# A change to a kernel

A Trainium2 kernel in raw Bass. Each change is traced through the code before it is run; then its result is given, and at the end why.

## The inputs

From the reference program:

~~~python
kernel_name = 'mk_conv_seq_d4_conv_nchw128_e1eb27'
~~~

The reference program's inputs, by name, type and shape:

~~~text
x: float32 [4, 128, 64, 64]
L0_conv_q_w: float32 [128, 128]
L0_conv_q_b: float32 [128]
L0_conv_v_w: float32 [128, 128]
L0_conv_v_b: float32 [128]
L0_conv_lw1_w: float32 [32, 128]
L0_conv_lw1_b: float32 [32]
L0_conv_lw2_w: float32 [1, 32]
L0_conv_lw2_b: float32 [1]
L0_conv_bw1_w: float32 [32, 128]
L0_conv_bw1_b: float32 [32]
L0_conv_bw2_w: float32 [1, 32]
L0_conv_bw2_b: float32 [1]
L0_conv_lin_w: float32 [128, 128, 3, 3]
L0_conv_lin_b: float32 [128]
L1_conv_W_in: float32 [128, 256]
L1_conv_K_conv: float32 [128, 1, 3, 3]
L1_conv_b_conv: float32 [128]
L1_conv_gamma: float32 [128]
L1_conv_beta: float32 [128]
L1_conv_W_dt: float32 [128, 136]
L1_conv_b_dt: float32 [136]
L1_conv_W_dtr: float32 [8, 128]
L1_conv_b_dtr: float32 [128]
L1_conv_A_log: float32 [128, 64]
L1_conv_D_param: float32 [128]
L1_conv_W_out: float32 [128, 128]
L2_conv_Wf: float32 [1, 128]
L2_conv_bf: float32 [1]
L2_conv_Wg: float32 [1, 128]
L2_conv_bg: float32 [1]
L2_conv_Wh: float32 [128, 128]
L2_conv_bh: float32 [128]
L3_conv_Win: float32 [512, 128]
L3_conv_conv_w: float32 [256, 1, 4]
L3_conv_conv_b: float32 [256]
L3_conv_Wx: float32 [40, 256]
L3_conv_Wdt: float32 [256, 8]
L3_conv_bdt: float32 [256]
L3_conv_A_log: float32 [256, 16]
L3_conv_D: float32 [256]
L3_conv_Wout: float32 [128, 256]
L3_conv_gn_w: float32 [128]
L3_conv_gn_b: float32 [128]
~~~

## The kernel

This version passes the check below. Parts that the changes do not touch are left out, as marked.

~~~python
from contextlib import ExitStack
import numpy as _np
import concourse.bass as bass
from concourse import mybir
F32 = mybir.dt.float32
BF16 = mybir.dt.bfloat16
ALU = mybir.AluOpType
ACT = mybir.ActivationFunctionType
AX = mybir.AxisListType
B, C, H, W = 4, 128, 64, 64
N = H * W
T = N // 128
BANK = 512
# ... lines 14 to 16 left out
    at, out = 0, {}
# ... lines 18 to 21 left out
MID = C // 4
# ... lines 23 to 25 left out
def sparse_attention_layer(nc, x, w, weights_in, first_in, rest_in):
    CH = 1024
# ... lines 28 to 37 left out
    with ctx:
        sb = lambda name, shape, dt=F32: ctx.enter_context(nc.sbuf_tensor("l0_" + name, shape, dt))
        sem = lambda name: ctx.enter_context(nc.semaphore("l0_" + name))
        wt = lambda name: w[:, L0_AT[name]]
        ident, ones = wt("ident"), wt("ones")
# ... lines 43 to 66 left out
        ps = ctx.enter_context(nc.psum_tensor("l0_ps", [128, 8, BANK], F32))
# ... lines 68 to 92 left out
        def _(pe):
# ... lines 94 to 99 left out
            with pe.Fori(0, B) as b:
# ... lines 101 to 126 left out
                for t in range(T):
                    p, at = t // 4 % 2, t // 8 * BANK + t % 4 * 128
                    own = slice(2 * MID * p, 2 * MID * (p + 1))
# ... lines 130 to 202 left out
        def _(act):
# ... lines 204 to 207 left out
            with act.Fori(0, B) as b:
# ... lines 209 to 220 left out
                def step(new, old, older, h):
# ... lines 222 to 231 left out
                    def copy(g):
                        act.wait_ge([even_mm, odd_mm][g % 2], (b * T + old) * (G // 2) + g // 2 + 1 + TURNED_CREDIT)
                        act.wait_ge(av_mm, (b * T + old) * G + g - 1 + AV_CREDIT)
                        nc.scalar.activation(attnT[:, g % 2, :], ps[:, 4 + g % 2, :],
                                             ACT.Copy).then_inc([even_out, odd_out][g % 2], 1)
# ... lines 237 to 242 left out
                    def out():
                        act.wait_ge(av_mm, (b * T + older) * G + G + AV_CREDIT)
                        nc.scalar.activation(y[:, ds(older * 2 + 1, 2), 1:W + 1],
                                             ps[:, 6 + h, 0:128].rearrange("p (a c) -> p a c", a=2),
                                             ACT.Copy).then_inc(o_out, 1)
# ... lines 248 to 379 left out
PARTS = 3
SEL = 32
# ... lines 382 to 386 left out
def scan_layer(nc, x, w, sel, weights_in, conv_weights):
    CH = 1024
    NC = N // CH
    NCH = B * NC
    PAIRS = S1 // 2
    BLK = CH // 128
    HS, DS, CS, XS = 4, 4, 5, 4
    ctx = ExitStack()
    with ctx:
        sb = lambda name, shape, dt=F32: ctx.enter_context(nc.sbuf_tensor("l1_" + name, shape, dt))
        sem = lambda name: ctx.enter_context(nc.semaphore("l1_" + name))
        wt = lambda name: w[:, L1_AT[name]]
        ident = wt("ident")
        half = lambda j: slice(j * BANK, (j + 1) * BANK)
# ... lines 401 to 403 left out
        hc = sb("hc", [128, CS, CH])
        decay = sb("decay", [128, DS, CH])
        xt = sb("xt", [128, XS, BANK])
        u = sb("u", [128, 2, CH])
        delta = sb("delta", [128, 2, CH])
        du = sb("du", [128, 2, CH])
        duT = sb("duT", [128, 2, BLK, 128])
# ... lines 411 to 427 left out
        ps = ctx.enter_context(nc.psum_tensor("l1_ps", [128, 8, BANK], F32))
        flat = lambda a: ps[:, a:a + 2, :].rearrange("p a b -> p (a b)")
        even_in, odd_in, y_sum = flat(0), flat(2), flat(4)
# ... lines 431 to 442 left out
        delta_ready = sem("delta_ready"); du_ready = sem("du_ready"); duT_mm = sem("duT_mm"); duT_out = sem("duT_out")
        conv_mm = sem("conv_mm"); silu_out = sem("silu_out"); g_out = sem("g_out")
        b_mm = sem("b_mm"); inp_done = sem("inp_done"); xt_ready = sem("xt_ready"); xt_mm = sem("xt_mm")
        decay_ready = sem("decay_ready"); scan_done = sem("scan_done"); kept = sem("kept")
        c_in = [sem(f"c_in_{i}") for i in range(CS)]
        hc_done = sem("hc_done"); sum_mm = sem("sum_mm"); y_out = sem("y_out"); yg_ready = sem("yg_ready")
        out_mm = sem("out_mm"); residual_done = sem("residual_done")
        def at_least(engine, signal, count):
            if count > 0:
                engine.wait_ge(signal, count)
# ... lines 453 to 458 left out
        def _(sp):
# ... lines 460 to 462 left out
            def load_row(K, q):
# ... lines 464 to 467 left out
                sp.dma_start(hc[:, unit % CS, :], rows_dram[unit:unit + 1, :].broadcast_to([128, CH]))\
                    .then_inc(c_in[unit % CS], 16)
# ... lines 470 to 477 left out
        def _(pe):
# ... lines 479 to 508 left out
            def prep_c(K, p, j):
# ... lines 510 to 513 left out
                nc.tensor.matmul(prep_ps[0:S1, :], wt("c_w"), u[:, p, half(j)], start=True, stop=True).then_inc(bc_mm, 1)
# ... lines 515 to 529 left out
            def prep_duT(K, p, j):
# ... lines 531 to 534 left out
                else:
                    pe.wait_ge(duT_out, 2 * K + 1)
# ... lines 537 to 555 left out
            def project(K, j):
# ... lines 557 to 561 left out
                elif K + 2 == NCH:
                    pe.wait_ge(duT_out, 2 * NCH)
                else:
                    pe.wait_ge(residual_done, 2 * K)
                nc.tensor.matmul(prep_ps, wt("out_w"), yg[:, half(j)], start=True, stop=True).then_inc(out_mm, 1)
            def broadcast_B(P, p):
                k = P % PAIRS
                if k == 0:
                    pe.wait_ge(stack_ready, P // PAIRS + 1)
# ... lines 571 to 583 left out
            def add_state(unit):
                K, q = divmod(unit, S1)
                if q == 0:
                    at_least(pe, y_out, K)
                pe.wait_ge(hc_done, unit + 1)
                for j in range(2):
                    ins = nc.tensor.matmul(y_sum[:, half(j)], ident, hc[:, unit % CS, half(j)], start=q == 0,
                                           stop=q == S1 - 1)
                ins.then_inc(sum_mm, 1)
# ... lines 593 to 648 left out
        def _(act):
            def u_copy(K, p, j):
# ... lines 651 to 653 left out
                nc.scalar.activation(u[:, p, half(j)], prep_ps, ACT.Identity).then_inc(u_out, 1)
            def roots(K):
# ... lines 656 to 658 left out
                nc.scalar.activation(root[:], root[:], ACT.Exp, scale=-0.5).then_inc(root_ready, 1)
# ... lines 660 to 688 left out
            def soft_exp(K, p):
# ... lines 690 to 693 left out
                nc.scalar.activation(z1[:], z1[:], ACT.Exp, scale=-1.0).then_inc(exp_ln, 1)
# ... lines 695 to 701 left out
            def duT_copy(K, p, j):
                act.wait_ge(duT_mm, 2 * K + j + 1)
                nc.scalar.activation(duT[:, p, 4 * j:4 * j + 4, :].rearrange("p t d -> p (t d)"), prep_ps,
                                     ACT.Identity).then_inc(duT_out, 1)
            def silu(K, j):
# ... lines 707 to 709 left out
                nc.scalar.activation(cg[:, half(j)], conv_ps, ACT.Silu, bias=wt("conv_b")).then_inc(silu_out, 1)
                nc.scalar.preload_act_table_set("natural_log_exp_and_others")
            def decays(unit, p):
                K, q = divmod(unit, S1)
                if q == 0:
                    act.wait_ge(delta_ready, K + 1)
                at_least(act, scan_done, unit - DS + 1)
                nc.scalar.activation(decay[:, unit % DS, :], delta[:, p, :], ACT.Exp,
                                     scale=wt("A")[:, q:q + 1]).then_inc(decay_ready, 1)
            def odd_input(P, p):
                K, k = divmod(P, PAIRS)
                if k == 0:
                    act.wait_ge(duT_out, 2 * K + 2)
                    act.wait_ge(bt_ready, K + 1)
                for hf in range(2):
                    at_least(act, xt_mm, 2 * P + hf - XS + 1)
                    for t in range(4):
                        blk = 4 * hf + t
                        ins = nc.scalar.activation(xt[:, (2 * P + hf) % XS, t * 128:(t + 1) * 128], duT[:, p, blk, :],
# ... lines 729 to 732 left out
            nc.scalar.activation(wt("A"), wt("A"), ACT.Exp).then_inc(A_ready, 1)
# ... lines 734 to 755 left out
            for K in range(NCH):
                p = K % 2
                for k in range(PAIRS):
                    P = K * PAIRS + k
                    if P + 1 < NCH * PAIRS:
                        own = p if k + 1 < PAIRS else 1 - p
                        decays(2 * P + 2, own)
                        odd_input(P + 1, own)
                        decays(2 * P + 3, own)
# ... lines 765 to 793 left out
        def _(pool):
            def squares(K, p):
                pool.wait_ge(u_out, 2 * K + 2)
                at_least(pool, delta_ready, K)
                nc.gpsimd.tensor_tensor(usq[:], u[:, p, :], u[:, p, :], ALU.mult).then_inc(squared, 1)
            def split_rest(K):
                pool.wait_ge(part_ready, 2 * K + 1)
                own = rest[0:PARTS * SEL, :]
                nc.gpsimd.tensor_tensor(own, own, part[:], ALU.subtract).then_inc(rest_ready, 1)
# ... lines 803 to 806 left out
            def soft_max(K, p):
                pool.wait_ge(exp_ln, 3 * K + 3)
                nc.gpsimd.tensor_tensor(delta[:, p, :], delta[:, p, :], z2[:], ALU.add).then_inc(low_ready, 1)
# ... lines 810 to 812 left out
            def soft_sum(K, p):
                pool.wait_ge(low_ready, 2 * K + 2)
                nc.gpsimd.tensor_tensor(delta[:, p, :], delta[:, p, :], z3[:], ALU.add).then_inc(delta_ready, 1)
            def input_rate(K, p):
                pool.wait_ge(delta_ready, K + 1)
                pool.wait_ge(u_ready, 2 * K + 2)
                nc.gpsimd.tensor_tensor(du[:, p, :], delta[:, p, :], u[:, p, :], ALU.mult).then_inc(du_ready, 1)
            def add_conv(K):
                pool.wait_ge(g_out, 2 * K + 2)
                pool.wait_ge(y_out, K + 1)
                nc.gpsimd.tensor_tensor(yg[:], yg[:], cg[:], ALU.add).then_inc(yg_ready, 1)
            def product(unit):
                pool.wait_ge(c_in[unit % CS], 16 * (unit // CS) + 16)
                pool.wait_ge(scan_done, unit + 1)
                nc.gpsimd.tensor_tensor(hc[:, unit % CS, :], h[:, unit % HS, :], hc[:, unit % CS, :],
                                        ALU.mult).then_inc(hc_done, 1)
# ... lines 829 to 835 left out
            for K in range(NCH):
                p = K % 2
                for k in range(PAIRS):
                    P = K * PAIRS + k
# ... lines 840 to 860 left out
        def _(dve):
# ... lines 862 to 873 left out
            def scale_u(K, p, j):
                dve.wait_ge(rstd_mm, 2 * K + j + 1)
                part_u = u[:, p, half(j)]
# ... lines 877 to 883 left out
            def gate_conv(K, j):
                dve.wait_ge(silu_out, 2 * K + j + 1)
                part_g = cg[:, half(j)]
                nc.vector.scalar_tensor_tensor(out=part_g, in0=conv_ps, scalar=wt("conv_b"), in1=part_g, op0=ALU.add,
                                               op1=ALU.mult).then_inc(g_out, 1)
            def add_y(K, p):
                dve.wait_ge(sum_mm, (K + 1) * S1)
                at_least(dve, out_mm, 2 * K)
                nc.vector.scalar_tensor_tensor(out=yg[:], in0=u[:, p, :], scalar=wt("D"), in1=y_sum, op0=ALU.mult,
                                               op1=ALU.add).then_inc(y_out, 1)
            def residual(K, j):
                dve.wait_ge(out_mm, 2 * K + j + 1)
                own = x[:, K * CH + j * BANK:K * CH + (j + 1) * BANK]
                nc.vector.tensor_tensor(own, own, prep_ps, ALU.add).then_inc(residual_done, 1)
            def even_input(P, p):
                if P % PAIRS == 0:
                    dve.wait_ge(du_ready, P // PAIRS + 1)
                dve.wait_ge(b_mm, P + 1)
                nc.vector.tensor_tensor(even_in, du[:, p, :], even_in, ALU.mult).then_inc(inp_done, 1)
            def scan(P, odd):
                unit = 2 * P + odd
                K, q = divmod(unit, S1)
                if odd:
# ... lines 907 to 910 left out
                dve.wait_ge(decay_ready, unit + 1)
                at_least(dve, hc_done, unit - HS + 1)
                before = carry[:, q:q + 1] if K % NC else zero[:]
                nc.vector.tensor_tensor_scan(h[:, unit % HS, :], decay[:, unit % DS, :], odd_in if odd else even_in,
# ... lines 915 to 927 left out
            nc.vector.tensor_scalar(wt("A"), wt("A"), -1.0, None, ALU.mult).then_inc(setup, 1)
# ... lines 929 to 937 left out
            for K in range(NCH):
                p = K % 2
                for k in range(PAIRS):
                    P = K * PAIRS + k
# ... lines 942 to 945 left out
                    if P + 1 < NCH * PAIRS:
                        even_input(P + 1, p if k + 1 < PAIRS else 1 - p)
# ... lines 948 to 970 left out
def rank_one_attention_layer(nc, x, w, weights_in, x_dram):
    BANK_ORDER = [*range(1, NB), 0]
    ctx = ExitStack()
    with ctx:
        sb = lambda name, shape, dt=F32: ctx.enter_context(nc.sbuf_tensor("l2_" + name, shape, dt))
        sem = lambda name: ctx.enter_context(nc.semaphore("l2_" + name))
# ... lines 977 to 991 left out
        ps = ctx.enter_context(nc.psum_tensor("l2_ps", [128, 8, BANK], F32))
# ... lines 993 to 995 left out
        exp_ready = sem("exp_ready"); hs_ready = sem("hs_ready"); tile_mm = sem("tile_mm"); sum_mm = sem("sum_mm")
# ... lines 997 to 999 left out
        def _(sp):
            for b in range(B):
                for j in range(0, NB, 2):
                    sp.wait_ge(bank_free, NB + b * NB + j + 2)
                    at = slice(b * N + j * BANK, b * N + (j + 2) * BANK)
# ... lines 1005 to 1007 left out
        def _(pe):
            pe.sem_inc(tile_mm, 2)
            pe.wait_ge(weights_in, 16)
            with pe.Fori(0, B) as b:
# ... lines 1012 to 1022 left out
                for n, j in enumerate(BANK_ORDER):
# ... lines 1024 to 1030 left out
                def tile(t, s, start=False, stop=False):
                    pe.wait_ge(hs_ready, b * T + t + 1)
                    for j in range(NB):
                        ins = nc.tensor.matmul(ps[:, j, :], hs[:, s, :], E[:, s, j * BANK:(j + 1) * BANK], start=start,
                                               stop=stop)
                        if stop:
                            ins.then_inc(sum_mm, 1)
# ... lines 1038 to 1044 left out
                pe.wait_ge(sum_mm, b * NB + NB)
                pe.sem_inc(tile_mm, 1)
        @block.scalar
        def _(act):
            act.wait_ge(weights_in, 16)
            with act.Fori(0, B) as b:
                for n, j in enumerate(BANK_ORDER):
# ... lines 1052 to 1055 left out
                with act.Fori(0, T - 1, 2) as t:
                    for s in range(2):
                        act.wait_ge(tile_mm, b * T + t + s + 1)
                        nc.scalar.activation(E[:, s, :], g[:], ACT.Exp, scale=f[:, ds(t + s, 1)],
# ... lines 1060 to 1062 left out
        def _(dve):
            dve.sem_inc(bank_free, NB)
            dve.wait_ge(weights_in, 16)
            with dve.Fori(0, B) as b:
                nc.vector.tensor_copy(xb[:], x[:, ds(b * N, N)]).then_inc(xb_ready, 1)
                for n, j in enumerate(BANK_ORDER):
# ... lines 1069 to 1085 left out
                for n, j in enumerate(BANK_ORDER):
# ... lines 1087 to 1097 left out
                for j in range(NB):
                    dve.wait_ge(sum_mm, b * NB + j + 1)
# ... lines 1100 to 1103 left out
TI = DI // 128
S3 = 16
# ... lines 1106 to 1110 left out
C_AT = ODD_AT + S3 // 2
L3_WEIGHTS = [("u_w", DI), ("z_w", DI), ("bc_w", TI * 128), ("dtr_w", DI), ("out_w", DI), ("ident", C),
              ("A", TI * S3), ("conv_b", TI), ("dtr_b", TI), ("D", TI), ("gn_w", 1), ("gn_b", 1),
              ("group_mean", C), ("below_top", 2), ("minus_one", 1)]
L3_AT, L3_WIDTH = columns(L3_WEIGHTS)
def two_way_scan_layer(nc, x_dram, w, w3, conv3, sel, weights_in, retired, out):
    L = B * N
    CH = 1024
    NCH = L // CH
    NK = 2 * NCH
    NS = NK * TI
    PAIRS = S3 // 2
    BLK = CH // 128
    HS, DS, CS, XS = 4, 4, 5, 4
    ctx = ExitStack()
    with ctx:
        sb = lambda name, shape, dt=F32: ctx.enter_context(nc.sbuf_tensor("l3_" + name, shape, dt))
        sem = lambda name: ctx.enter_context(nc.semaphore("l3_" + name))
        rows_dram = nc.dram_tensor("l3_rows_dram", [NK * S3, CH], F32, kind="Internal").ap()
# ... lines 1130 to 1132 left out
        ident = wt("ident")
        col = lambda name, i, n=1: w[:, L3_AT[name].start + i:L3_AT[name].start + i + n]
        half = lambda j: slice(j * BANK, (j + 1) * BANK)
        taps = sb("taps", [128, K3, DI])
        ring = sb("ring", [128, (HS + DS + CS) * CH])
        slots = lambda at, n: ring[:, at * CH:(at + n) * CH].rearrange("p (s n) -> p s n", s=n)
        h, decay, hc = slots(0, HS), slots(HS, DS), slots(HS + DS, CS)
        xw = sb("xw", [128, 3, CH + PAD])
        xt = sb("xt", [128, XS, BANK])
# ... lines 1142 to 1147 stand in the diff
        stack = sb("stack", [PARTS * SEL, 2, CH], BF16)
        z1, z2, z3 = (sb(f"z{i}", [128, CH]) for i in (1, 2, 3))
        yg = sb("yg", [128, 3, CH])
        rest = sb("rest", [128, CH])
        part = sb("part", [PARTS * SEL, CH], BF16)
# ... lines 1153 to 1155 left out
        carry = sb("carry", [128, TI * S3])
# ... lines 1157 to 1159 left out
        ps = ctx.enter_context(nc.psum_tensor("l3_ps", [128, 8, BANK], F32))
        flat = lambda a: ps[:, a:a + 2, :].rearrange("p a b -> p (a b)")
        even_in, odd_in, y_sum = flat(0), flat(2), flat(4)
        odd_bank = lambda hf: ps[:, 2 + hf, :]
        U, V = ps[:, 6, :], ps[:, 7, :]
# ... lines 1165 to 1168 left out
        bc_mm = sem("bc_mm"); rest_out = sem("rest_out"); part_ready = sem("part_ready"); rest_ready = sem("rest_ready")
        stack_ready = sem("stack_ready"); rows_stored = sem("rows_stored"); bt_mm = sem("bt_mm"); bt_ready = sem("bt_ready")
        delta_mm = sem("delta_mm"); delta_out = sem("delta_out"); exp_ln = sem("exp_ln")
        max_ready = sem("max_ready"); low_ready = sem("low_ready"); delta_ready = sem("delta_ready")
        du_ready = sem("du_ready"); duT_mm = sem("duT_mm"); duT_out = sem("duT_out")
# ... lines 1174 to 1179 stand in the diff
        def at_least(engine, signal, count):
            if count > 0:
                engine.wait_ge(signal, count)
        def place(K):
            d, c = divmod(K, NCH)
            return (NCH - 1 - c) * CH if d else c * CH
        forward = lambda K: K < NCH
        def keeps_before(P):
            d, i = divmod(P, NCH * TI * PAIRS)
            kept_pairs = (NCH - 1) * TI * PAIRS
# ... lines 1190 to 1194 left out
        with nc.Block() as block:
            @block.sync
            def _(sp):
# ... lines 1198 to 1206 left out
                def store_rows(K):
                    sp.wait_ge(rest_out, 2 * K + 2)
                    sp.dma_start(rows_dram[K * S3:(K + 1) * S3, :], rest[C_AT:C_AT + S3, :]).then_inc(rows_stored, 16)
                def load_c(S, q):
                    K = S // TI
                    unit = S * S3 + q
                    if q == 0 and S % TI == 0:
                        sp.wait_ge(rows_stored, 16 * K + 16)
# ... lines 1215 to 1220 stand in the diff
                    sp.dma_start(gate_dram[:, e * L + place(K):e * L + place(K) + CH], gate[:, e, :])\
                        .then_inc(gate_stored, 16)
                def load_gate(S):
                    K, e = divmod(S, TI)
                    sp.wait_ge(gated_ready, S - 1)
# ... lines 1226 to 1234 left out
                    sp.wait_ge(recon_ready, 2 * K + 2)
                    sp.dma_start(recon_dram[:, place(K):place(K) + CH], recon[:]).then_inc(recon_stored, 16)
                sp.dma_start(w, w3).then_inc(weights_in, 16)
                sp.dma_start(conv_rows, conv3).then_inc(weights_in, 16)
# ... lines 1239 to 1244 stand in the diff
                        load_c(S, q)
                        if q == 2 and e == 1 and K + 1 < NK:
                            store_rows(K + 1)
                        if q == 3 and e == 0 and K > 1:
                            store_recon(K - 2)
                        if q == 4 and e == 0 and 3 <= K + 2 < NK:
                            load_x(K + 2)
                        if q == 6 and not forward(K):
# ... lines 1253 to 1258 stand in the diff
                load_recon(NK - 1)
                store_recon(NK - 1)
                sp.wait_ge(recon_stored, 16 * NK)
            @block.tensor
            def _(pe):
                def conv(n, some):
# ... lines 1265 to 1269 left out
                    for k in some:
                        at = j * BANK + (k if forward(K) else PAD - k)
                        ins = nc.tensor.matmul([U, V][j], taps[:, k, e * 128:(e + 1) * 128], xw[:, K % 3, at:at + BANK],
# ... lines 1273 to 1275 left out
                def project_z(S, j):
                    K, e = divmod(S, TI)
                    at = PAD + j * BANK
                    nc.tensor.matmul([V, U][j], col("z_w", e * 128, 128), xw[:, K % 3, at:at + BANK], start=True,
                                     stop=True).then_inc(z_mm, 1)
                def project_bc(K, j):
                    pe.wait_ge(u_out, 4 * K + 3 + j)
                    for e in range(TI):
                        ins = nc.tensor.matmul([U, V][j], col("bc_w", e * 128, 128), u[:, K % 2, e, half(j)],
                                               start=e == 0, stop=e == TI - 1)
                    ins.then_inc(bc_mm, 1)
                def turn_B(K):
                    pe.wait_ge(rest_out, 2 * K + 2)
                    for t in range(BLK):
                        ins = nc.tensor.transpose(V[:, t * SEL:(t + 1) * SEL], rest[DT_AT:128, t * 128:(t + 1) * 128],
                                                  w[DT_AT:128, L3_AT["ident"].start + DT_AT:L3_AT["ident"].stop])
                    ins.then_inc(bt_mm, 1)
                def project_delta(T, j):
                    e = T % TI
                    nc.tensor.matmul([V, U][j], w[DT_AT:DT_AT + R3, L3_AT["dtr_w"].start + e * 128:L3_AT["dtr_w"].start + (e + 1) * 128],
                                     rest[DT_AT:DT_AT + R3, half(j)], start=True, stop=True).then_inc(delta_mm, 1)
                def turn_du(T, j):
                    pe.wait_ge(du_ready, T + 1)
                    for t in range(4):
                        at = j * BANK + t * 128
                        ins = nc.tensor.transpose([V, U][j][:, t * 128:(t + 1) * 128], du[:, T % 2, at:at + 128], ident)
                    ins.then_inc(duT_mm, 1)
                def project_out(K, j):
                    pe.wait_ge(gated_ready, 2 * K + 2)
                    for e in range(TI):
                        ins = nc.tensor.matmul([U, V][j], col("out_w", e * 128, 128), yg[:, (K * TI + e) % 3, half(j)],
                                               start=e == 0, stop=e == TI - 1)
                    ins.then_inc(out_mm, 1)
                def broadcast_B(P):
                    S, r = divmod(P, PAIRS)
# ... lines 1311 to 1314 left out
                    for j in range(2):
                        ins = nc.tensor.matmul(even_in[:, half(j)], sel[:, r * 128:(r + 1) * 128], stack[:, K % 2, half(j)],
                                               start=True, stop=True)
                    ins.then_inc(b_mm, 1)
                def turn_back(P):
                    at_least(pe, scan_done, 2 * P)
                    for hf in range(2):
                        pe.wait_ge(xt_ready, 2 * P + hf + 1)
                        for t in range(4):
# ... lines 1324 to 1338 stand in the diff
                    more = S + 1 < NS
                    if r == 0 and more:
                        pe.wait_ge(duT_out, 2 * S + 2)
                        if e == 1:
                            pe.wait_ge(rest_out, 2 * K + 4)
                        elif K > 1:
# ... lines 1345 to 1360 left out
                    if r in (3, 4) and n < 4 * NK:
                        if r == 3 and forward(K):
                            pe.wait_ge(gate_out, 2 * S + 1)
                        elif r == 3 and e == 1:
# ... lines 1365 to 1369 left out
                    if r == 5:
                        if forward(K):
                            pe.wait_ge(gate_out, 2 * S + 2)
                        elif n < 4 * NK:
                            pe.wait_ge(u_out, n + 1)
                        elif more:
                            pe.wait_ge(delta_out, 2 * S + 4)
                    if r == 6 and more:
                        if n < 4 * NK:
                            pe.wait_ge(u_out, n + 2)
                        elif e == 1:
# ... lines 1381 to 1387 left out
                    if r == 7 and more:
                        pe.wait_ge(duT_out, 2 * S + 3)
# ... lines 1390 to 1405 left out
                for n in (4, 5):
                    conv(n, range(K3))
                pe.wait_ge(u_out, 6)
                for j in range(2):
                    turn_du(0, j)
# ... lines 1411 to 1425 stand in the diff
            @block.scalar
            def _(act):
                def silu_u(n):
                    K, e, j = n // 4, n // 2 % 2, n % 2
                    act.wait_ge(u_mm, n + 1)
                    at_least(act, y_out, 2 * K + e - 3)
                    nc.scalar.activation(u[:, K % 2, e, half(j)], [U, V][j], ACT.Silu, bias=col("conv_b", e)).then_inc(u_out, 1)
                def silu_z(S, j):
# ... lines 1434 to 1437 left out
                    nc.scalar.activation(gate[:, e, half(j)], [V, U][j], ACT.Silu).then_inc(gate_out, 1)
                def exp_set():
                    nc.scalar.preload_act_table_set("natural_log_exp_and_others")
                def rest_copy(K, j):
# ... lines 1442 to 1446 left out
                    nc.scalar.activation(rest[:, half(j)], [U, V][j], ACT.Copy).then_inc(rest_out, 1)
# ... lines 1448 to 1455 left out
                def delta_copy(T, j):
                    act.wait_ge(delta_mm, 2 * T + j + 1)
                    nc.scalar.activation(delta[:, T % 2, half(j)], [V, U][j], ACT.Identity,
                                         bias=col("dtr_b", T % TI)).then_inc(delta_out, 1)
                def soft_exp(T):
                    act.wait_ge(delta_out, 2 * T + 2)
                    at_least(act, delta_ready, T)
                    nc.scalar.activation(z1[:], delta[:, T % 2, :], ACT.Abs)
                    act.drain()
                    nc.scalar.activation(z1[:], z1[:], ACT.Exp, scale=-1.0).then_inc(exp_ln, 1)
                def soft_log(T):
                    act.wait_ge(exp_ln, 3 * T + 1)
                    at_least(act, low_ready, T)
                    at_least(act, delta_ready, T)
                    nc.scalar.activation(z3[:], z1[:], ACT.Identity, bias=1.0)
                    act.drain()
                    nc.scalar.activation(z3[:], z3[:], ACT.Identity, bias=wt("minus_one")).then_inc(exp_ln, 1)
# ... lines 1473 to 1480 stand in the diff
                    nc.scalar.activation(recon[:, half(j)], [U, V][j], ACT.Copy).then_inc(recon_ready, 1)
                def decays(unit):
# ... lines 1483 to 1490 stand in the diff
                    K = S // TI
                    if r == 0:
                        act.wait_ge(duT_out, 2 * S + 2)
                        act.wait_ge(bt_ready, K + 1)
                    for hf in range(2):
                        at_least(act, xt_mm, 2 * P + hf - XS + 1)
                        for t in range(4):
                            ins = nc.scalar.activation(xt[:, (2 * P + hf) % XS, t * 128:(t + 1) * 128],
                                                       duT[:, S % 2, 4 * hf + t, :], ACT.Identity,
                                                       scale=BT[:, K % 2, 4 * hf + t, r:r + 1])
                        ins.then_inc(xt_ready, 1)
                def pieces(S, r):
                    K, e = divmod(S, TI)
                    n = 2 * S + 6
                    more = S + 1 < NS
                    if r == 0 and more:
                        for j in range(2):
                            delta_copy(S + 1, j)
                    if r == 1 and more:
                        soft_exp(S + 1)
                    if r == 1 and e == 1 and K + 1 < NK:
                        split_high(K + 1)
                    if r == 2 and more:
                        soft_log(S + 1)
                    if r == 3 and e == 1 and K + 1 < NK:
                        split_middle(K + 1)
                    if r == 2 and forward(K):
                        silu_u(n)
                        silu_z(S, 0)
                        exp_set()
                    if r == 4 and forward(K):
                        silu_u(n + 1)
                        silu_z(S, 1)
                        exp_set()
                    if r == 4 and not forward(K) and n < 4 * NK:
                        silu_u(n)
                        silu_u(n + 1)
                        exp_set()
                    if r == 6 and more:
                        for j in range(2):
                            duT_copy(S + 1, j)
                    if r in (5, 7) and e == 0 and K + 1 < NK:
                        rest_copy(K + 1, r // 7)
                    if r in (5, 7) and e == 1 and K and forward(K - 1):
                        result_copy(K - 1, r // 7)
                act.wait_ge(weights_in, 32)
                exp_set()
                nc.scalar.activation(wt("A"), wt("A"), ACT.Exp).then_inc(A_ready, 1)
# ... lines 1539 to 1558 left out
                for P in range(NS * PAIRS):
                    if P + 1 < NS * PAIRS:
# ... lines 1561 to 1563 left out
                    pieces(*divmod(P, PAIRS))
            @block.gpsimd
            def _(pool):
                def split_rest(K):
                    pool.wait_ge(part_ready, 2 * K + 1)
                    own = rest[0:PARTS * SEL, :]
                    nc.gpsimd.tensor_tensor(own, own, part[:], ALU.subtract).then_inc(rest_ready, 1)
# ... lines 1571 to 1577 left out
                def soft_sum(T):
                    pool.wait_ge(max_ready, T + 1)
                    pool.wait_ge(low_ready, T + 1)
                    nc.gpsimd.tensor_tensor(delta[:, T % 2, :], delta[:, T % 2, :], z3[:], ALU.add).then_inc(delta_ready, 1)
                def input_rate(T):
                    K, e = divmod(T, TI)
                    pool.wait_ge(delta_ready, T + 1)
                    pool.wait_ge(u_out, 4 * K + 2 * e + 2)
                    nc.gpsimd.tensor_tensor(du[:, T % 2, :], delta[:, T % 2, :], u[:, K % 2, e, :],
                                            ALU.mult).then_inc(du_ready, 1)
                def gating(S):
                    K, e = divmod(S, TI)
                    pool.wait_ge(y_out, S + 1)
# ... lines 1591 to 1595 left out
                def product(unit):
                    pool.wait_ge(c_in[unit % CS], 16 * (unit // CS) + 16)
                    pool.wait_ge(scan_done, unit + 1)
                    nc.gpsimd.tensor_tensor(hc[:, unit % CS, :], h[:, unit % HS, :], hc[:, unit % CS, :],
                                            ALU.mult).then_inc(hc_done, 1)
# ... lines 1601 to 1605 left out
                for P in range(NS * PAIRS):
                    S, r = divmod(P, PAIRS)
# ... lines 1608 to 1616 left out
                    if S + 1 < NS:
# ... lines 1618 to 1623 left out
                gating(NS - 1)
            @block.vector
            def _(dve):
                def bt_copy(K):
                    dve.wait_ge(bt_mm, K + 1)
                    turned = V[:, 0:BLK * SEL].rearrange("p (t n) -> p t n", t=BLK)
                    nc.vector.tensor_copy(BT[:, K % 2, :, :], turned[:, :, R3:R3 + S3 // 2]).then_inc(bt_ready, 1)
                def soft_max(T):
                    dve.wait_ge(exp_ln, 3 * T + 3)
                    own = delta[:, T % 2, :]
                    nc.vector.scalar_tensor_tensor(out=own, in0=own, scalar=0.0, in1=z2[:], op0=ALU.max,
                                                   op1=ALU.add).then_inc(max_ready, 1)
                def add_y(S):
                    K, e = divmod(S, TI)
                    dve.wait_ge(sum_mm, (S + 1) * S3)
                    if S >= 3:
                        dve.wait_ge(out_mm, 2 * ((S - 3) // TI) + 2)
                    nc.vector.scalar_tensor_tensor(out=yg[:, S % 3, :], in0=u[:, K % 2, e, :], scalar=col("D", e),
                                                   in1=y_sum, op0=ALU.mult, op1=ALU.add).then_inc(y_out, 1)
                def result(K, j):
# ... lines 1644 to 1646 left out
                    nc.vector.tensor_tensor(recon[:, half(j)], loaded[:, half(j)], [U, V][j], ALU.add).then_inc(recon_ready, 1)
                    dve.wait_ge(recon_ready, 2 * K + j + 1)
                    nc.vector.bn_stats(stats[:, place(K) // BANK + j, :], recon[:, half(j)])
                def even_input(P):
                    S, r = divmod(P, PAIRS)
# ... lines 1652 to 1655 left out
                def scan(P, odd):
                    unit = 2 * P + odd
                    S, q = divmod(unit, S3)
                    K, e = divmod(S, TI)
                    order = slice(None) if forward(K) else slice(None, None, -1)
                    if odd:
# ... lines 1662 to 1665 left out
                    dve.wait_ge(decay_ready, unit + 1)
                    at_least(dve, hc_done, unit - HS + 1)
                    before = carry[:, e * S3 + q:e * S3 + q + 1] if K % NCH else zero[:]
                    x_now = odd_in if odd else even_in
                    nc.vector.tensor_tensor_scan(h[:, unit % HS, order], decay[:, unit % DS, order], x_now[:, order],
                                                 before, ALU.mult, ALU.add).then_inc(scan_done, 1)
                def keep(unit):
                    S, q = divmod(unit, S3)
                    K, e = divmod(S, TI)
                    at = CH - 1 if forward(K) else 0
                    dve.wait_ge(scan_done, unit + 1)
                    nc.vector.tensor_copy(carry[:, e * S3 + q:e * S3 + q + 1], h[:, unit % HS, at:at + 1]).then_inc(kept, 1)
                def pieces(S, r):
                    K, e = divmod(S, TI)
                    if e == 1 and K + 1 < NK:
                        if r == 1:
                            bt_copy(K + 1)
                    if S + 1 < NS:
                        if r == 3:
                            soft_max(S + 1)
                    if r in (5, 7) and e == 1 and K and not forward(K - 1):
                        result(K - 1, r // 7)
                    if r == 3 and S == (NCH - 2) * TI:
                        dve.wait_ge(z_mm, 4 * (NCH - 3) + 4)
                        nc.vector.memset(xw[:, NCH % 3, CH:CH + PAD], 0.0).then_inc(pad_ready, 1)
# ... lines 1691 to 1697 left out
                nc.vector.tensor_scalar(wt("A"), wt("A"), -1.0, None, ALU.mult).then_inc(setup, 1)
# ... lines 1699 to 1701 left out
                for P in range(NS * PAIRS):
                    S, r = divmod(P, PAIRS)
# ... lines 1704 to 1707 left out
                    if P + 1 < NS * PAIRS:
# ... lines 1709 to 1712 left out
                    pieces(S, r)
                add_y(NS - 1)
# ... lines 1715 to 1725 left out
        with nc.Block() as block:
            @block.sync
            def _(sp):
                def load(i):
                    at = slice(i * FC, (i + 1) * FC)
# ... lines 1731 to 1791 left out
        sem = lambda name: ctx.enter_context(nc.semaphore(name))
# ... lines 1793 to 1818 left out
def packed(at, width, entries):
    w = _np.zeros((128, width), _np.float32)
# ... lines 1821 to 1824 left out
def column(a):
    return a[:, None]
def rows(a, n=128):
    return _np.broadcast_to(a[None, :], (n, a.shape[0]))
def layer0_arrays(q_w, q_b, v_w, v_b, lw1_w, lw1_b, lw2_w, lw2_b, bw1_w, bw1_b, bw2_w, bw2_b, lin_w, lin_b):
    return packed(L0_AT, L0_WIDTH, [
        ("q_w", 0, q_w.T), ("v_w", 0, v_w.T), ("branch_w1", 0, lw1_w.T), ("branch_w1", MID, bw1_w.T),
        ("branch_w2", 0, _np.concatenate([lw2_w.T, _np.zeros((MID, 1))] * 2)),
        ("branch_w2", 1, _np.concatenate([_np.zeros((MID, 1)), bw2_w.T] * 2)),
        ("lin_w", 0, lin_w.transpose(1, 2, 3, 0).reshape(C, 9 * C)), ("v_b", 0, rows(v_b)), ("q_b", 0, column(q_b)),
        ("branch_b1", 0, column(_np.concatenate([lw1_b, bw1_b] * 2))), ("branch_b2", 0, rows(lw2_b)),
        ("branch_b2", 1, rows(bw2_b)), ("lin_b", 0, column(lin_b)), ("ident", 0, _np.eye(128)),
        ("ones", 0, _np.ones((128, C)))])
def layer1_arrays(W_in, K_conv, b_conv, gamma, beta, W_dt, b_dt, W_dtr, b_dtr, A_log, D_param, W_out):
    by_unit = _np.arange(S1).reshape(2, S1 // 2).T.reshape(-1)
    even_B, odd_B, all_C = slice(R1, R1 + SEL), slice(R1 + SEL, R1 + S1), R1 + S1 + by_unit
    low_rank = _np.zeros((128, C), _np.float32)
    low_rank[DT_AT:DT_AT + R1] = W_dtr
    below_top = _np.zeros((128, 2), _np.float32)
    below_top[SEL:3 * SEL, 0] = 1
    below_top[2 * SEL:3 * SEL, 1] = 1
    entries = [("in_w", 0, W_in[:, :C]), ("bdt_w", DT_AT, W_dt[:, :R1]), ("c_w", 0, W_dt[:, all_C]),
               ("bt_w", 0, W_dt[:, odd_B]), ("bt_b", 0, rows(b_dt[odd_B])), ("dtr_w", 0, low_rank),
               ("out_w", 0, W_out), ("ident", 0, _np.eye(128)), ("ones", 0, _np.ones((128, 1))),
               ("A", 0, A_log[:, by_unit]), ("below_top", 0, below_top), ("minus_one", 0, _np.full((128, 1), -1)),
               ("bdt_b", 0, column(_np.concatenate([b_dt[even_B]] * PARTS + [b_dt[:R1]]))),
               ("c_b", 0, column(b_dt[all_C])), ("conv_b", 0, column(b_conv)), ("gamma", 0, column(gamma)),
               ("beta", 0, column(beta)), ("dtr_b", 0, column(b_dtr)), ("D", 0, column(D_param))]
    entries += [("bdt_w", a * SEL, W_dt[:, even_B]) for a in range(PARTS)]
    taps = rows(K_conv[:, 0].transpose(1, 2, 0).reshape(9 * C))
    return packed(L1_AT, L1_WIDTH, entries), _np.concatenate([W_in[:, C:], taps], 1)
# ... lines 1856 to 1858 left out
def layer3_arrays(Win, conv_w, conv_b, Wx, Wdt, bdt, A_log, D, Wout, gn_w, gn_b):
    by_unit = _np.arange(S3).reshape(2, S3 // 2).T.reshape(-1)
    B_rows, C_rows = Wx[R3:R3 + S3], Wx[R3 + S3:]
    entries = [("u_w", 0, Win[:DI].T), ("z_w", 0, Win[DI:].T), ("gn_w", 0, column(gn_w)),
               ("gn_b", 0, column(gn_b)), ("ident", 0, _np.eye(128))]
    for e in range(TI):
        own = slice(e * 128, (e + 1) * 128)
        for a in range(PARTS):
# ... lines 1867 to 1873 stand in the diff
        group_mean[first:first + GROUP, first:first + GROUP] = 1 / GROUP
    below_top = _np.zeros((128, 2), _np.float32)
    below_top[SEL:3 * SEL, 0] = 1
    below_top[2 * SEL:3 * SEL, 1] = 1
    low_rank = _np.zeros((128, DI), _np.float32)
    low_rank[DT_AT:DT_AT + R3] = Wdt.T
    entries += [("dtr_w", 0, low_rank), ("group_mean", 0, group_mean), ("below_top", 0, below_top),
                ("minus_one", 0, _np.full((128, 1), -1))]
    return packed(L3_AT, L3_WIDTH, entries), rows(conv_w[:, 0].T.reshape(K3 * DI))
def one_hot_rows():
    select = _np.zeros((PARTS * SEL, SEL, 128), _np.float32)
# ... lines 1885 to 1888 left out
def kernel(**inputs):
    import concourse.bacc as _bacc
    from concourse.bass_utils import run_bass_kernel_spmd as _run
    own = lambda layer: {k[len(layer) + 1:]: _np.asarray(v) for k, v in inputs.items() if k.startswith(layer)}
    w1, conv1 = layer1_arrays(**own("L1_conv"))
    w3, conv3 = layer3_arrays(**own("L3_conv"))
    arrays = {"x_in": _np.asarray(inputs["x"]), "w0": layer0_arrays(**own("L0_conv")), "w1": w1, "conv1": conv1,
              "w2": layer2_arrays(**own("L2_conv")), "w3": w3, "conv3": conv3, "one_hots": one_hot_rows()}
    arrays = {name: _np.ascontiguousarray(a) for name, a in arrays.items()}
# ... lines 1898 to 1904 left out
~~~

## The check

Each version is built for the chip and then run in the instruction-level simulator with its race detector on. The run must end, and the outputs must be finite and agree with the reference within bounds. A version can fail by a data race, a semaphore race, a deadlock, NaN or inf, wrong values, a read of memory that it has not written, or a refusal by the build. The simulator fills memory that was never written with NaN and refuses most reads of bytes that still belong to an earlier tile.

## Change 1, to the kernel above

~~~diff
--- before.py
+++ after.py
@@ -1142,6 +1142,7 @@
         u = sb("u", [128, 2, TI, CH])
         gate = sb("gate", [128, TI, CH])
         delta = sb("delta", [128, 2, CH])
+        crossed = sb("crossed", [128, 2, CH])
         du = sb("du", [128, 2, CH])
         duT = sb("duT", [128, 2, BLK, 128])
         BT = sb("BT", [128, 2, BLK, S3 // 2])
@@ -1174,6 +1175,8 @@
         b_mm = sem("b_mm"); inp_done = sem("inp_done"); xt_ready = sem("xt_ready"); xt_mm = sem("xt_mm")
         decay_ready = sem("decay_ready"); scan_done = sem("scan_done"); kept = sem("kept")
         c_in = [sem(f"c_in_{i}") for i in range(CS)]
+        first_half_mm = sem("first_half_mm")
+        crossed_in = [sem(f"crossed_in_{i}") for i in range(2)]
         hc_done = sem("hc_done"); sum_mm = sem("sum_mm"); y_out = sem("y_out"); gated_ready = sem("gated_ready")
         out_mm = sem("out_mm"); recon_ready = sem("recon_ready"); recon_stored = sem("recon_stored")
         recon_loaded = sem("recon_loaded")
@@ -1215,6 +1218,12 @@
                     at_least(sp, sum_mm, unit - CS + 1)
                     sp.dma_start(hc[:, unit % CS, :], rows_dram[K * S3 + q:K * S3 + q + 1, :].broadcast_to([128, CH]))\
                         .then_inc(c_in[unit % CS], 16)
+                def cross_delta(T):
+                    sp.wait_ge(delta_ready, T + 1)
+                    at_least(sp, decay_ready, S3 * (T - 1))
+                    for side in range(2):
+                        sp.dma_start(crossed[64 * side:64 * side + 64, T % 2, :],
+                                     delta[64 - 64 * side:128 - 64 * side, T % 2, :]).then_inc(crossed_in[T % 2], 16)
                 def store_gate(S):
                     K, e = divmod(S, TI)
                     sp.wait_ge(gate_out, 2 * S + 2)
@@ -1239,6 +1248,7 @@
                 for K in range(3):
                     load_x(K)
                 store_rows(0)
+                cross_delta(0)
                 for S in range(NS):
                     K, e = divmod(S, TI)
                     for q in range(S3):
@@ -1253,6 +1263,8 @@
                             load_gate(S)
                         if q == 8 and e == 0 and K and not forward(K - 1):
                             load_recon(K - 1)
+                        if q == 11 and S + 1 < NS:
+                            cross_delta(S + 1)
                         if q == 12 and forward(K):
                             store_gate(S)
                 store_recon(NK - 2)
@@ -1324,15 +1336,24 @@
                             ins = nc.tensor.transpose(odd_bank(hf)[:, t * 128:(t + 1) * 128],
                                                       xt[:, (2 * P + hf) % XS, t * 128:(t + 1) * 128], ident)
                         ins.then_inc(xt_mm, 1)
-                def add_state(unit):
-                    S, q = divmod(unit, S3)
-                    if q == 0:
-                        at_least(pe, y_out, S)
-                    pe.wait_ge(hc_done, unit + 1)
-                    for j in range(2):
-                        ins = nc.tensor.matmul(y_sum[:, half(j)], ident, hc[:, unit % CS, half(j)], start=q == 0,
-                                               stop=q == S3 - 1)
-                    ins.then_inc(sum_mm, 1)
+                def add_pair(P, phase):
+                    S, r = divmod(P, PAIRS)
+                    if phase == 0:
+                        if r == 0:
+                            at_least(pe, y_out, S)
+                        pe.wait_ge(hc_done, 2 * P + 2)
+                        at_least(pe, sum_mm, 2 * P)
+                    else:
+                        pe.wait_ge(first_half_mm, P + 1)
+                    lower, upper = slice(0, 64), slice(64, 128)
+                    for own, other, j in ((lower, upper, phase), (upper, lower, 1 - phase)):
+                        for odd, to in enumerate((own, other)):
+                            ins = nc.tensor.matmul(ps[to, 4 + j, :], ident[own, own], hc[own, (2 * P + odd) % CS, half(j)],
+                                                   start=r == 0 and phase == 0, stop=r == PAIRS - 1 and phase == 1)
+                    if phase == 1:
+                        ins.then_inc(sum_mm, 2)
+                    else:
+                        ins.then_inc(first_half_mm, 1)
                 def pieces(S, r):
                     K, e = divmod(S, TI)
                     n = 2 * S + 6
@@ -1411,15 +1432,15 @@
                 broadcast_B(0)
                 for P in range(NS * PAIRS):
                     turn_back(P)
+                    pieces(*divmod(P, PAIRS))
                     if P:
-                        add_state(2 * P - 2)
-                    pieces(*divmod(P, PAIRS))
+                        add_pair(P - 1, 0)
                     if P + 1 < NS * PAIRS:
                         broadcast_B(P + 1)
                     if P:
-                        add_state(2 * P - 1)
-                for unit in range(2 * NS * PAIRS - 2, 2 * NS * PAIRS):
-                    add_state(unit)
+                        add_pair(P - 1, 1)
+                add_pair(NS * PAIRS - 1, 0)
+                add_pair(NS * PAIRS - 1, 1)
                 pe.wait_ge(recon_ready, 2 * NK - 2)
                 for j in range(2):
                     project_out(NK - 1, j)
@@ -1473,8 +1494,8 @@
                     nc.scalar.activation(z2[:], z1[:], ACT.Ln, bias=1.0).then_inc(exp_ln, 1)
                 def duT_copy(T, j):
                     act.wait_ge(duT_mm, 2 * T + j + 1)
-                    nc.scalar.activation(duT[:, T % 2, 4 * j:4 * j + 4, :].rearrange("p t d -> p (t d)"), [V, U][j],
-                                         ACT.Copy).then_inc(duT_out, 1)
+                    nc.scalar.activation(duT[:, T % 2, 4 * j:4 * j + 4, :].rearrange("p t (s d) -> p t s d", s=2)[:, :, ::-1, :],
+                                         [V, U][j].rearrange("p (t s d) -> p t s d", t=4, s=2), ACT.Copy).then_inc(duT_out, 1)
                 def result_copy(K, j):
                     act.wait_ge(out_mm, 2 * K + j + 1)
                     at_least(act, recon_stored, 16 * K)
@@ -1483,8 +1504,10 @@
                     S, q = divmod(unit, S3)
                     if q == 0:
                         act.wait_ge(delta_ready, S + 1)
+                    if q == 1:
+                        act.wait_ge(crossed_in[S % 2], 32 * (S // 2) + 32)
                     at_least(act, scan_done, unit - DS + 1)
-                    nc.scalar.activation(decay[:, unit % DS, :], delta[:, S % 2, :], ACT.Exp,
+                    nc.scalar.activation(decay[:, unit % DS, :], (crossed if q % 2 else delta)[:, S % 2, :], ACT.Exp,
                                          scale=col("A", S % TI * S3 + q)).then_inc(decay_ready, 1)
                 def odd_input(P):
                     S, r = divmod(P, PAIRS)
@@ -1867,7 +1890,8 @@
             entries.append(("bc_w", e * 128 + a * SEL, B_rows[:S3 // 2, own].T))
         entries += [("bc_w", e * 128 + DT_AT, Wx[:R3, own].T), ("bc_w", e * 128 + ODD_AT, B_rows[S3 // 2:, own].T),
                     ("bc_w", e * 128 + C_AT, C_rows[by_unit][:, own].T), ("out_w", e * 128, Wout[:, own].T),
-                    ("A", e * S3, A_log[own][:, by_unit]), ("conv_b", e, column(conv_b[own])),
+                    ("A", e * S3, _np.where(_np.arange(S3) % 2, _np.roll(A_log[own][:, by_unit], 64, 0), A_log[own][:, by_unit])),
+                    ("conv_b", e, column(conv_b[own])),
                     ("dtr_b", e, column(bdt[own])), ("D", e, column(D[own]))]
     group_mean = _np.zeros((C, C), _np.float32)
     for first in range(0, C, GROUP):
~~~

### Trace

1. The hunks in order.
- `crossed`: a new l3 SBUF buffer [128, 2, CH] F32, 8 KiB per partition.
- Semaphores: `first_half_mm` and `crossed_in[0..1]` are new.
- SP: new `cross_delta(T)`, two 64-partition DMAs; called for T=0 before the loop and for S+1 at q==11.
- PE: `add_state(unit)` becomes `add_pair(P, phase)`, 64x64 matmuls into banks 4 and 5; `sum_mm` rises by 2 per pair.
- PE loop: `pieces` moves ahead of the state sum; the tail is two phases.
- ACT: `duT_copy` swaps the 64-channel halves; odd decays read `crossed`.
- Host: the odd columns of "A" are rolled by 64 rows.

2. Space and names. 8 KiB is added. The visible l3 buffers (ring 52 KiB, xw 12, u 16, z 12, yg 12, six of 8, and smaller ones) come to roughly 165 KiB, but several declarations and the outer buffers are left out, so the total cannot be formed. Every new name is declared in the same scope before use.

3. Do odd units stay consistent in the crossed layout? `duT[..., (s d)]` receives channel c at column (c+64)%128. The source view is `p (t s d)` with t=4, s=2, d=64, and the destination reverses s, so the shapes agree as [128,4,2,64]. `odd_input` scales by BT, which is per time step on partitions, so the channel order does not matter there. `turn_back` transposes to partition = crossed channel. Decay for odd q is exp(A·delta) with `crossed[p] = delta[(p+64)%128]`, and the host rolls that column of A by 64, which gives A[(p+64)%128]. The exp and the multiplication by -1 on chip are elementwise. `carry` is per q, hence in the same layout, and the C row is a broadcast over all partitions. Even units use `du` and `delta` unchanged. The printed readers of duT are only `odd_input`. The layouts agree.

4. Does `add_pair` sum each region exactly once per unit?
Phase 0 has (lower, upper, j=0) then (upper, lower, j=1): even lower to bank 4 lower, odd lower to bank 4 upper, even upper to bank 5 upper, odd upper to bank 5 lower.
Phase 1 has even lower to bank 5 lower, odd lower to bank 5 upper, even upper to bank 4 upper, odd upper to bank 4 lower.
Bank 4 lower therefore gets even lower plus odd upper, whose true channels are the lower ones. The other three regions are right likewise. `ident[own, own]` is a 64x64 identity for both halves.

5. Accumulation flags. At r==0 phase 0 each of the four regions gets `start` once, before its phase 1 write. The Trainium skill's PSUM page says such a clear covers the bank on the quadrants written; lower is quadrants 0-1 and upper 2-3, so no start clears another region's bits. `stop` comes at r==7 phase 1, the last write of each region.

6. Could two row tiles write one bank at once? That is the hazard the same page warns of. Within a phase row tile 0 owns one bank and row tile 64 the other. From phase 0 to phase 1 the banks change owner, and `pe.wait_ge(first_half_mm, P + 1)` stands between; the increment sits on the phase's last matmul, and the TensorE page says matmuls complete in program order. From phase 1 of pair P-1 to phase 0 of pair P, `at_least(pe, sum_mm, 2 * P)` stands between: for P=1 it asks 2, for P=2 it asks 4, both reached by the earlier phase 1. At a new S, `y_out` also orders against the DVE read. This hazard is closed.

7. Are the operands legal? lhsT and rhs start at the same partition, 0 or 64, and the output starts at 0 or 64, all allowed tile positions. The increment of 2 on a matmul differs from the usual 1; the overview lists compute increments as 1, yet layer 2 uses `pe.sem_inc(tile_mm, 2)`, a sequencer increment and not the same form. Whether the builder objects is not shown, so a small doubt remains.

8. Readers of `sum_mm`. `load_c` asks unit-4: unit 5 asks 1 and now gets it at 2, unit 6 asks 2, unit 7 asks 3 and gets it at 4. `add_pair(P)` needs units 2P and 2P+1 loaded; unit 2P+1 asks 2P-3, satisfied at 2P-2, which is pair P-2 done. No cycle. `add_y` asks (S+1)*16, reached exactly by pair 8S+7. The hc slots are still released only after both phases have read them.

9. Is `crossed` safe? Writer `cross_delta(T)` waits `delta_ready` T+1, the final soft_sum, so delta is complete. For slot T%2 it waits `decay_ready` 16(T-1), so all decays of T-2 have finished: T=2 asks 16, T=3 asks 32. The reader at q==1 waits `32 * (S // 2) + 32`: S=0 gives 32, S=2 gives 64, both DMAs at full count. DMAs of T+2 on the same semaphore start only after decays that follow ACT's wait, so mixed counts cannot satisfy it.
The reverse hazard is delta: `delta_copy(T+2)` overwrites the slot the DMA reads. ACT runs it in pieces of S=T+1, r=0, after `decays(16T+1)` on the same engine had waited for both DMAs. That line closes it.

10. Does SP stall in a cycle? At q==11 it has issued units 0-11 of S, then waits `delta_ready` S+2. ACT runs soft_exp at r=1 and soft_log at r=2; DVE runs soft_max at r=3. Pool's slot for soft_sum is left out. turn_du must feed `duT_copy` from r=6, so it presumably comes by r=5, and products up to unit 11 have their rows. If soft_sum stood after product 12 there would be a cycle; the printed lines do not show that. ACT's next block, `decays(16S+17)`, occurs at r=7, later than soft_log. In the prologue `cross_delta(0)` follows store_rows(0) and needs only delta 0, which uses no C row.

11. PE reordering. In iteration P, pieces now run with `sum_mm` at 2P-2, so rows up to unit 2P+2 can load; pool can reach product(2P+1). At r=0 the visible waits (`duT_out` 2S+2, `rest_out` 2K+4) come from earlier ACT pieces, and not from add_y(S-1). silu_u at r=2 asks y_out S, given after iteration r=0. broadcast_B(P+1) now also follows hc_done 2P; that is product(2P-1), whose scan turn_back(P) had already awaited. Pool does not need broadcast_B(P+1) for it. The tail adds the last pair in both phases before `project_out`.

12. Weighing. No race, wrong layout or cycle was found. Residual risk lies in the unseen pool slot of soft_sum, the unseen space total and the matmul increment of 2. The riskiest new access is row tile 64 writing bank 4 in phase 1 just after row tile 0 did; `pe.wait_ge(first_half_mm, P + 1)` closes it. The forecast is a pass.

Verdict before the run: it passes the check (chance of passing: 80 in 100).

### Result

The version passed the check. It also gave the right result on a Trainium2 chip.

## Why change 1 passed

A near version failed with a data race:

~~~text
PsumBankConflict: PSUM bank conflict (core 0): PE WRITE(l3_ps) and the earlier PE WRITE(l3_ps) both use PSUM bank 5, partitions 0-31, and nothing orders them: the earlier instruction is PE instruction #19722 and engine PE is only synchronized with PE instructions through #19708. PSUM collision: two Tensor Engine matmuls from different row tiles (stationary operands at SBUF partitions 64 and 0, tiling mode 64x64) write the same PSUM bank quadrant (partitions 0-63 and 0-63) without ordering. The PE array runs different row tiles of one tiling mode concurrently; on trn2 this is NRT error 1004 (PSUM_COLLISION) at 4 or more fp32 columns per matmul and silently wrong sums at 1-2 columns.
[cut]
~~~

From that version to this one:

~~~diff
--- before.py
+++ after.py
@@ -1343,4 +1343,7 @@
                             at_least(pe, y_out, S)
                         pe.wait_ge(hc_done, 2 * P + 2)
+                        at_least(pe, sum_mm, 2 * P)
+                    else:
+                        pe.wait_ge(first_half_mm, P + 1)
                     lower, upper = slice(0, 64), slice(64, 128)
                     for own, other, j in ((lower, upper, phase), (upper, lower, 1 - phase)):
@@ -1350,5 +1353,5 @@
                     if phase == 1:
                         ins.then_inc(sum_mm, 2)
-                    elif P >= NS * PAIRS - 2:
+                    else:
                         ins.then_inc(first_half_mm, 1)
                 def pieces(S, r):
@@ -1435,10 +1438,7 @@
                     if P + 1 < NS * PAIRS:
                         broadcast_B(P + 1)
-                    else:
-                        pe.wait_ge(first_half_mm, 1)
                     if P:
                         add_pair(P - 1, 1)
                 add_pair(NS * PAIRS - 1, 0)
-                pe.wait_ge(first_half_mm, 2)
                 add_pair(NS * PAIRS - 1, 1)
                 pe.wait_ge(recon_ready, 2 * NK - 2)
~~~

The riskiest place is PSUM banks 4 and 5 between two phases. In phase 0, the matmuls with stationary operands at partitions 0-63 write bank 4, and those at 64-127 write bank 5. Phase 1 swaps the banks, and the next pair swaps them back. So bank 5, partitions 0-63, receives the odd unit's upper half from row tile 64 in phase 0 and the even unit's lower half from row tile 0 in phase 1.

The rule, from the message and from the PSUM page of the Trainium skill, is that different row tiles of one tiling mode must not write one bank quadrant unordered. `pe.wait_ge(first_half_mm, P + 1)` orders phase 0 before phase 1, and `at_least(pe, sum_mm, 2 * P)` orders phase 1 before the next pair's phase 0.

The near version raised `first_half_mm` only under `elif P >= NS * PAIRS - 2`, waited on it only at the end, and had no wait on `sum_mm` in `add_pair`. Its message names bank 5 and stationary partitions 64 and 0, which fits the boundary from phase 0 to phase 1; the instructions are not mapped to a pair. Within one S, the next pair's phase 0 is not ordered there either. At that phase 0 `hc_done` 2P+2 rests, through the row load of unit 2P+1, on `sum_mm` only up to 2P-3, so pair P-1 is not covered.

The trace in hindsight. Step 6 decided it: it named the row-tile hazard and both waits, and its counts of 2 for P=1 and 4 for P=2 are right. Recounted: `load_c` asks unit-4; eight pairs add 16 to `sum_mm`; T=2 and T=3 ask `decay_ready` 16 and 32; slot 0 of `crossed` asks 32, then 64. Step 2's space total and step 10's place of soft_sum ("presumably comes by r=5") rested on left-out lines. Step 11 saw only part of the PE waits. The pass settles these three for this program, and also step 7's doubt about `ins.then_inc(sum_mm, 2)`, which built and ran on the chip.

To carry over. When a matmul is split into 64-row tiles that take turns on the same PSUM banks, list which row tile writes each bank quadrant in each phase, and look for a completion wait at every swap, including the one from the last phase of a step to the first phase of the next.
